# A change to a kernel

A Trainium2 kernel in raw Bass. Each change is traced through the code before it is run; then its result is given, and at the end why.

## The inputs

The reference program's inputs, by name, type and shape:

~~~text
x: float32 [6250, 256]
src: int32 [100000]
dst: int32 [100000]
edge_weight: float32 [100000]
L0_gnn_eps: float32 [1]
L0_gnn_W1: float32 [256, 256]
L0_gnn_b1: float32 [256]
L0_gnn_g1: float32 [256]
L0_gnn_be1: float32 [256]
L0_gnn_W2: float32 [256, 256]
L0_gnn_b2: float32 [256]
L0_gnn_g2: float32 [256]
L0_gnn_be2: float32 [256]
L0_ffn_Wr: float32 [256, 8]
L0_ffn_br: float32 [8]
L0_ffn_ln_g: float32 [8, 256]
L0_ffn_ln_b: float32 [8, 256]
L0_ffn_W1: float32 [8, 256, 1024]
L0_ffn_b1: float32 [8, 1024]
L0_ffn_W2: float32 [8, 1024, 256]
L0_ffn_b2: float32 [8, 256]
L1_gnn_c1_w1: float32 [256, 256]
L1_gnn_c1_b1: float32 [256]
L1_gnn_c1_w2: float32 [256, 256]
L1_gnn_c1_b2: float32 [256]
L1_gnn_c1_g: float32 [256]
L1_gnn_c1_b: float32 [256]
L1_gnn_bn1_g: float32 [256]
L1_gnn_bn1_b: float32 [256]
L1_gnn_c2_w1: float32 [256, 256]
L1_gnn_c2_b1: float32 [256]
L1_gnn_c2_w2: float32 [256, 256]
L1_gnn_c2_b2: float32 [256]
L1_gnn_c2_g: float32 [256]
L1_gnn_c2_b: float32 [256]
L1_gnn_bn2_g: float32 [256]
L1_gnn_bn2_b: float32 [256]
L1_ffn_sW1: float32 [256, 256]
L1_ffn_sb1: float32 [256]
L1_ffn_sW2: float32 [256, 128]
L1_ffn_sb2: float32 [128]
L1_ffn_sW3: float32 [128, 256]
L1_ffn_sb3: float32 [256]
L1_ffn_eW1: float32 [4, 256, 128]
L1_ffn_eb1: float32 [4, 128]
L1_ffn_eW2: float32 [4, 128, 64]
L1_ffn_eb2: float32 [4, 64]
L1_ffn_eW3: float32 [4, 64, 256]
L1_ffn_eb3: float32 [4, 256]
L1_ffn_gW: float32 [256, 4]
L1_ffn_gb: float32 [4]
~~~

## The kernel

This version passes the check below. Parts that the changes do not touch are left out, as marked.

~~~python
from contextlib import ExitStack
import numpy as np
import concourse.bass as bass
from concourse import mybir
F32 = mybir.dt.float32
I32 = mybir.dt.int32
I16 = mybir.dt.int16
BF16 = mybir.dt.bfloat16
ALU = mybir.AluOpType
ACT = mybir.ActivationFunctionType
AX = mybir.AxisListType
P = 128
N = 6250
D = 256
KD = D // P
NB = 50
FULL = N // P
REST = N - FULL * P
BLK = 2 * P
NJ = NB // 2
LAST = N - (NJ - 1) * BLK
EDGES = 100000
SRC, DST, WEIGHT = range(3)
EPT = 784
G = 4
NG = EPT // G
GE = G * P
GR = NG // 2
RING = 7
LEAD = 3
UN = 6
# ... lines 32 to 38 stand in the diff
EPS = 1e-5
E8, H = 8, 1024
KH = H // P
TOK = 256
MT = (2 * N - E8) // TOK + E8
SPARE = MT * TOK
# ... lines 45 to 47 left out
STEPS_MIN = -(-2 * N // (TOK * SLOTS_FFN))
BIG = 1e4
CLAMPED = "node numbers are clamped to 0..N-1 before the ranges are made"
def take(eng, sem, n=1):
    eng.wait_ge(sem, n)
    eng.sem_inc(sem, -n)
def chain(eng, ins, sem):
    ins.then_inc(sem, 1)
    take(eng, sem)
class Chip:
    pass
def stage(nc, fn, name):
    with ExitStack() as ctx:
        tag, used = f"{name}{nc.next_id()}", []
        def sb(what, shape, dt=F32):
            return ctx.enter_context(nc.sbuf_tensor(f"{tag}_{what}", shape, dt))
        def sem(what):
            used.append(nc.alloc_semaphore(f"{tag}_{what}"))
            return used[-1]
# ... lines 67 to 72 left out
def carve(area, start, shape):
    size = int(np.prod(shape))
    v = area[:, start:start + size]
    if len(shape) == 2:
        v = v.rearrange("p (a b) -> p a b", b=shape[1])
    if len(shape) == 3:
        v = v.rearrange("p (a b c) -> p a b c", b=shape[1], c=shape[2])
# ... lines 80 to 83 left out
def prepare(nc, c, a):
    def run(block, sb, sem):
        af = flat(c.A)
        names = ("src", "dst", "edge_weight")
        order = (DST, SRC, WEIGHT)
        size = 2 * GE
        raw = [af[0:GR, i * size:(i + 1) * size] for i in range(3)]
        raw = [raw[0].bitcast(I32), raw[1].bitcast(I32), raw[2]]
        at = 3 * size + ZERO
        turned = [af[0:GR, at + i * size:at + (i + 1) * size] for i in range(3)]
        src_half = af[0:GR, PROW + 2 * P:PROW + 2 * P + GE].bitcast(I16)
        hi_i = af[:, 2 * EPT:3 * EPT].bitcast(I32)
# ... lines 96 to 146 stand in the diff
            pool.affine_select(out=c.ident[:], in_=c.ident[:], compare_op=ALU.not_equal, fill=1.0,
                               base=0, pattern=[[-1, P]], channel_multiplier=1).then_inc(consts, 1)
            pool.affine_select(out=c.upper[:], in_=c.upper[:], compare_op=ALU.is_gt, fill=0.0,
                               base=0, pattern=[[1, P]], channel_multiplier=-1).then_inc(consts, 1)
            pool.iota(c.iota[:], pattern=[[1, P]], base=0, channel_multiplier=0,
                      allow_small_or_imprecise_dtypes=True).then_inc(consts, 1)
            pool.iota(c.node[:], pattern=[[P, NB]], base=0, channel_multiplier=1,
# ... lines 154 to 164 stand in the diff
            for n, i in enumerate(order):
                pe.wait_ge(floats, n + 1)
                for h in range(2):
                    for j in range(G):
# ... lines 169 to 174 stand in the diff
            dve.memset(raw[DST][:, GE:2 * GE], N - 1).then_inc(pads, 1)
            dve.memset(raw[SRC][:, GE:2 * GE], 0).then_inc(v, 1)
            dve.memset(raw[WEIGHT][:, GE:2 * GE], 0.0).then_inc(v, 1)
            dve.memset(c.X[:, FULL:NB, :], 0.0).then_inc(v, 1)
            dve.memset(c.prow, 0.0).then_inc(v, 1)
# ... lines 180 to 188 stand in the diff
            take(dve, v, 2)
# ... lines 190 to 201 stand in the diff
                    dve.wait_ge(list_turned, n * 2 + h + 1)
                    dve.tensor_copy(c.edges[:, i, h * GR * G:(h + 1) * GR * G].rearrange("p (g j) -> p j g", j=G),
                                    c.ps[i * 2 + h][:, 0:GR * G].rearrange("p (j g) -> p j g", j=G)).then_inc(list_copied, 1)
            take(dve, list_copied, 6)
            dve.wait_ge(floats, 3)
            dve.wait_ge(consts, 5)
            row_of, other = c.row_of, c.other
            local = c.edges[:, DST, :].rearrange("p (g t) -> p g t", t=G)
            first = c.dst_ranges[:].rearrange("p (g w) -> p g w", w=2)[:, :, 0]
            tt(c.not_after[:], c.ones[:], c.upper[:], ALU.subtract).then_inc(v, 1)
            dve.tensor_copy(hi_i, c.edges[:, SRC, :]).then_inc(v, 1)
            ts(row_of, c.edges[:, SRC, :], float(NB), None, ALU.mult).then_inc(v, 1)
            take(dve, v, 3)
            chain(dve, ts(hi_i, hi_i, P.bit_length() - 1, None, ALU.logical_shift_right), v)
# ... lines 216 to 222 stand in the diff
    stage(nc, run, "prepare")
def load_w(eng, c, slot, w_dram):
    eng.dma_start(c.w[slot][:], w_dram.rearrange("(k p) n -> p k n", p=P)).then_inc(c.w_in[slot], 16)
def lanes_of(c, h):
    return flat(c.T)[:, MSG:MSG + LR * GE // 2].bitcast(I16).rearrange("p (h e) -> p h e", h=LR)[:, h % LR, :]
def load_lane(eng, c, g, h):
    eng.dma_start(lanes_of(c, h), c.src_dram[bass.ds(g * GE, GE)][None, :].to_broadcast([P, GE])).then_inc(c.lane_in[h], 16)
def scattered_sum(nc, c, a):
    LOOPS, TAIL = NG // UN, NG % UN
    NS = UN * G
    assert NS % COPIES == 0 and UN % 2 == 0 and UN % LR == 0
    def run(block, sb, sem):
        tf = flat(c.T)
        msg = carve(tf, 0, (LR * G, D))
        at = MSG + LR * GE // 2
        same = [carve(tf, at + h * GE, (G, P)) for h in range(LR)]
        at += LR * GE
        picks = [carve(tf, at + s * GE, (G, P)) for s in range(3)]
        at += 3 * GE
        coef = [tf[:, at + s * GE:at + (s + 1) * GE] for s in range(3)]
        minus_mean = sb("minus_mean", [P, NB])
        seen, moved = sb("seen", [P, G]), sb("moved", [P, G])
        goal, idx = sb("goal", [P, LR, G]), sb("idx", [P, LR, G], I32)
        rest = sb("rest", [P, G])
        out, mix = [c.ps[0:2], c.ps[2:4]], c.ps[4:7]
        rings = lambda name: [sem(f"{name}{h}") for h in range(LR)]
        three = lambda name: [sem(f"{name}{s}") for s in range(3)]
        v, small = sem("v"), sem("small")
        lane_free, same_free, goal_ready = (rings(n) for n in ("lane_free", "same_free", "goal_ready"))
        pick_ready, pick_free = three("pick_ready"), three("pick_free")
        mixed, mix_free, coef_ready, coef_free = (three(n) for n in ("mixed", "mix_free", "coef_ready", "coef_free"))
# ... lines 254 to 260 stand in the diff
        late_act = late[-10:]
        def centre(act, tiles):
            for t in tiles:
                act.activation(c.X[:, t, :], c.X[:, t, :], ACT.Identity, bias=minus_mean[:, t:t + 1]).then_inc(centred, 1)
        def tiles_of(eng, g):
            _, (lo, hi) = nc.values_load_multi_w_load_instructions(
                c.dst_ranges[0:1, bass.ds(g * 2, 2)], engines=[eng], min_val=0, max_val=FULL + 1,
                skip_runtime_bounds_check_because=CLAMPED)
            return nc.s_assert_within(lo, 0, FULL, skip_runtime_bounds_check_because=CLAMPED), hi
        def within(b):
            return nc.s_assert_within(b, 0, FULL, skip_runtime_bounds_check_because=CLAMPED)
        def in_order(eng, ahead_of, now, between=lambda: None):
# ... lines 273 to 278 left out
            for g in range((LOOPS - 1) * UN, NG):
                if g + 1 < NG:
                    ahead_of((g + 1) // UN, (g + 1) % UN)
                now(g // UN, g % UN)
        @block.sync
        def _(sp):
            def lane(i, h):
                take(sp, lane_free[h % LR])
# ... lines 287 to 301 stand in the diff
                for h in range(UN):
                    lane(i, h)
            for h in range(TAIL):
                lane(LOOPS, h)
            sp.wait_ge(cols, 1)
            for lo, w, at in ((0, KD, 0), (KD * E8, KD, KD), (2 * KD * E8, KH, 2 * KD)):
                sp.dma_start(c.expert_dram[:, :, at:at + w].rearrange("e p w -> p e w"),
                             c.pcol[:, P + lo:P + lo + E8 * w].rearrange("p (e w) -> p e w", w=w)).then_inc(record_out, 16)
            sp.wait_ge(record_out, 48)
        @block.gpsimd
        def _(pool):
            def add_rows(i, h):
                take(pool, msg_ready[h % LR])
                for j in range(G):
                    at, n = h * G + j, h * G + j - COPIES
# ... lines 317 to 320 left out
                    else:
                        pool.wait_ge(c.blanked[at % COPIES], 16)
                    pool.sem_inc(msg_free[n // G % LR], 1)
                    pool.indirect_dma_start(c.sum_dram[at % COPIES],
# ... lines 325 to 336 left out
        def _(act):
# ... lines 338 to 347 left out
            def now(i, h):
# ... lines 349 to 355 left out
                act.copy(idx[:, r, :], goal[:, r, :])
# ... lines 357 to 372 left out
            if COPIES < G:
                act.sem_inc(msg_free[LR - 1], G - COPIES)
# ... lines 375 to 377 left out
        def _(pe):
# ... lines 379 to 384 left out
            def rows_of(b, s, p, first):
                take(pe, coef_ready[p])
                for j in range(G):
                    mm = pe.matmul(out[s][j // 2][:, j % 2 * D:(j % 2 + 1) * D], coef[p][:, j * P:(j + 1) * P], tile_at(c.X, b),
                                   start=(first and j % 2 == 0), stop=True, skip_group_check=True)
# ... lines 390 to 392 left out
            def now(i, h):
                s = h % 2
                lo, hi = tiles_of(mybir.EngineType.PE, i * UN + h)
                take(pe, out_free[s])
                rows_of(lo, s, s, True)
                with pe.If(lo + 1 < hi):
                    with pe.Fori(lo + 1, hi) as b:
                        mix_picks(h, 2)
# ... lines 401 to 407 stand in the diff
        @block.vector
        def _(dve):
            tt, ts = dve.tensor_tensor, dve.tensor_scalar
            def lane_firsts(i, h):
                g, r = i * UN + h, h % LR
                lane = lanes_of(c, h)
                dve.wait_ge(c.lane_in[h], i * 16 + 16)
                take(dve, same_free[r])
                for j in range(G):
                    ins = dve.scalar_tensor_tensor(same[r][:, j, :], lane[:, j * P:(j + 1) * P], c.edges[:, SRC, bass.ds(g * G + j, 1)],
# ... lines 418 to 420 left out
                chain(dve, dve.tensor_reduce(seen[:], same[r], AX.X, ALU.add), v)
                chain(dve, dve.scalar_tensor_tensor(moved[:], seen[:], 1.5, c.other[:, bass.ds(g * G, G)], ALU.is_gt, ALU.mult), v)
                tt(goal[:, r, :], moved[:], c.row_of[:, bass.ds(g * G, G)], ALU.add).then_inc(goal_ready[r], 1)
            def pick(g, s, key):
                take(dve, pick_free[s])
                for j in range(G):
                    ins = ts(picks[s][:, j, :], c.iota[:], key(j), c.edges[:, WEIGHT, bass.ds(g * G + j, 1)], ALU.is_equal, ALU.mult)
                ins.then_inc(pick_ready[s], 1)
            def ahead_of(i, h):
                lane_firsts(i, h)
                g = i * UN + h
                pick(g, h % 2, lambda j: c.edges[:, DST, bass.ds(g * G + j, 1)])
            def now(i, h):
                g = i * UN + h
                lo, hi = tiles_of(mybir.EngineType.DVE, g)
                with dve.If(lo + 1 < hi):
                    with dve.Fori(lo + 1, hi) as b:
                        skip = nc.s_assert_within(b - lo, 1, FULL, skip_runtime_bounds_check_because=CLAMPED)
                        chain(dve, ts(rest[:], c.edges[:, DST, bass.ds(g * G, G)], c.first[:, bass.ds(skip, 1)], None, ALU.subtract), v)
# ... lines 440 to 447 left out
            def means(tiles, n):
                at = slice(tiles[0], tiles[-1] + 1)
                for t in tiles:
                    stat_tile(dve, c, t)
                dve.drain().then_inc(v, 1)
                take(dve, v)
                chain(dve, tt(minus_mean[:, at], c.st[:, at, 1], c.st[:, at, 4], ALU.add), v)
# ... lines 455 to 461 stand in the diff
                means(late, 1)
                for t in late:
                    if t not in late_act:
                        ts(c.X[:, t, :], c.X[:, t, :], minus_mean[:, t:t + 1], None, ALU.add).then_inc(centred, 1)
                finish_stats(dve, go, done, c, v)
                dve.sem_inc(scaled, 1)
                dve.wait_ge(c.eps_in, 16)
                chain(dve, ts(c.eps[:], c.eps[:], 1.0, None, ALU.add), v)
                dve.wait_ge(par_turned, 2)
                dve.tensor_copy(c.pcol[:], c.ps[7][:, 0:2 * P]).then_inc(cols, 1)
            in_order(dve, ahead_of, now, statistics)
    stage(nc, run, "scattered_sum")
def stat_tile(dve, c, t):
    return dve.bn_stats(c.st[:, bass.ds(t, 1), :].rearrange("p a s -> p (a s)"), tile_at(c.X, t))
# ... lines 476 to 489 left out
def finish_stats(dve, act_go, act_done, c, v, at=slice(0, NB)):
    begin_stats(dve, act_go, c, v, at)
    finish_roots(dve, act_done, c, v, at)
def norm_block(act, c, out, j):
    for q in range(2):
        t = j * 2 + q
        ins = act.activation(out[:, q, :], tile_at(c.X, t), ACT.Identity,
                             bias=c.shift[:, bass.ds(t, 1)], scale=c.rstd[:, bass.ds(t, 1)])
    return ins
def norm_tile(dve, out, c, t, scale):
    return dve.tensor_scalar(out, tile_at(c.X, t), c.mean[:, bass.ds(t, 1)], scale[:, bass.ds(t, 1)],
# ... lines 501 to 504 left out
def segment_sum(nc, c, edges, take_from, add_to, ranges, next_slot, next_w):
    def run(block, sb, sem):
# ... lines 507 to 509 left out
        idx, edge = sb("idx", [P, RING, G], I32), sb("edge", [P, RING, 3, G])
        acc = c.ps[0:3]
# ... lines 512 to 515 left out
        v, zero = sem("v"), sem("zero")
        def node_tiles(eng, g):
            _, (lo, hi) = nc.values_load_multi_w_load_instructions(
                ranges[0:1, bass.ds(g * 2, 2)], engines=[eng], min_val=0, max_val=FULL + 1, skip_runtime_bounds_check_because=CLAMPED)
            return nc.s_assert_within(lo, 0, FULL, skip_runtime_bounds_check_because=CLAMPED), hi
# ... lines 521 to 533 left out
        def _(act):
            def fetch(g, h):
                chain(act, act.copy(edge[:, h], edges[:, :, bass.ds(g * G, G)]), copied)
                act.sem_inc(keys_ready[h], 1)
                act.copy(idx[:, h, :], edge[:, h, take_from, :]).then_inc(idx_ready[h], 1)
# ... lines 539 to 573 left out
        def _(dve):
            def matrices(h, skip, s):
                cols = c.iota[:][:, None, :].to_broadcast([P, G, P])
# ... lines 577 to 582 left out
            def add(b, s):
                take(dve, summed[s])
                cols = c.T[:, :, bass.ds(b * P, P)]
# ... lines 586 to 635 left out
    at = c.pat[name][0] + skip
# ... lines 637 to 676 left out
def summed_product(nc, c, w, w_ready, bias, gamma, beta):
    CH = 2
    NC = -(-NJ // CH)
    RC = 4 if COPIES == 3 else 3
    def run(block, sb, sem):
# ... lines 682 to 684 left out
        part = [carve(flat(c.A), r * COPIES * CH * BLK * KD, (COPIES, CH * BLK * KD)) for r in range(RC)]
# ... lines 686 to 689 left out
        turned, in_t, prod, out_free = pair(sem, "turned"), sem("in_t"), pair(sem, "prod"), pair(sem, "out_free")
# ... lines 691 to 706 left out
        def _(act):
            def copy(j):
                s = j % 2
                take(act, turned[s])
                act.sem_inc(row_free[s], 1)
                if j % CH == CH - 1:
                    act.sem_inc(part_free[j // CH % RC], 1)
                act.copy(cols_block(c, j), turn[s][:].rearrange("p (k n) -> p k n", k=KD)).then_inc(in_t, 1)
# ... lines 715 to 727 left out
        def _(pe):
            def turn_sum(j):
# ... lines 730 to 736 left out
                mm.then_inc(turned[s], 1)
# ... lines 738 to 867 left out
def norm_to_rows(nc, c, residual):
    def run(block, sb, sem):
# ... lines 870 to 872 left out
        ready, free, turned, v = pair(sem, "ready"), pair(sem, "free"), pair(sem, "turned"), sem("v")
# ... lines 874 to 884 left out
        def _(pe):
            def turn_cols(j, s):
# ... lines 887 to 891 left out
                mm.then_inc(turned[s], 1)
# ... lines 893 to 916 left out
def message_rows(nc, c, w, w_ready, b_dram, from_x):
    def run(block, sb, sem):
# ... lines 919 to 921 left out
        rows = c.A
# ... lines 923 to 925 left out
        row_ready, turned, col_ready, col_free = (pair(sem, n) for n in ("row_ready", "turned", "col_ready", "col_free"))
        prod, out_free, added = pair(sem, "prod"), pair(sem, "out_free"), sem("added")
        @block.sync
        def _(sp):
            sp.dma_start(bias[:], b_dram[None, :].to_broadcast([P, D])).then_inc(w_in, 16)
            sp.wait_ge(w_in, 16)
            with sp.Fori(0, NJ) as j:
                take(sp, stored)
                sp.dma_start(c.h_dram[bass.ds(j * BLK, BLK), :].rearrange("(t p) d -> p t d", p=P),
                             rows[:, bass.ds(j * 2, 2), :]).then_inc(h_out, 16)
# ... lines 936 to 954 left out
        def _(pe):
            def turn_rows(s):
                take(pe, row_ready[s])
                turn_to_cols(pe, c, row[s], turn[s]).then_inc(turned[s], 1)
# ... lines 959 to 972 left out
        def _(dve):
            def copy(s):
                take(dve, turned[s])
                take(dve, col_free[s])
                dve.sem_inc(row_free[s], 1)
                dve.tensor_copy(col[s][:], turn[s][:].rearrange("p (k n) -> p k n", k=KD)).then_inc(col_ready[s], 1)
            def add(j, s):
                take(dve, prod[s])
                dve.sem_inc(col_free[s], 1)
                for q in range(2):
                    dve.tensor_tensor(tile_at(rows, j * 2 + q), out[s][:, q * D:(q + 1) * D], bias[:], ALU.add).then_inc(kept, 1)
# ... lines 984 to 1003 left out
def router(nc, c, a, wr_name, br_name, ne, moe):
    HB, HR = 5, 3
    XC = 10
    def run(block, sb, sem):
# ... lines 1008 to 1014 left out
        top, total, p1, p2, first, q1, q2 = small[:7]
# ... lines 1016 to 1018 left out
        row_ready, turned, col_ready, col_free, lg_ready = (pair(sem, n) for n in ("row_ready", "turned", "col_ready", "col_free", "lg_ready"))
# ... lines 1020 to 1029 left out
        lane_i, full, over = (sb(n, sh, dt) if moe else None
# ... lines 1031 to 1040 left out
        def _(sp):
            sp.dma_start(wr[:], a[wr_name].rearrange("(k p) n -> p k n", p=P)).then_inc(w_in, 16)
            sp.dma_start(br[:], a[br_name][None, :].to_broadcast([P, ne])).then_inc(w_in, 16)
            sp.wait_ge(w_in, 32)
            if moe:
# ... lines 1046 to 1050 left out
                for k in range(2):
                    y = token_rows(c, k).rearrange("(p t) d -> p t d", t=NB)
                    sp.dma_start(y[REST:P, FULL:NB, :], c.A[REST:P, FULL:NB, :]).then_inc(x_out, 16)
                    sp.dma_start(y[0:REST, FULL + 1, :], c.A[0:REST, FULL + 1, :]).then_inc(x_out, 16)
# ... lines 1055 to 1105 left out
        def _(pe):
            def turn_rows(s):
                take(pe, row_ready[s])
                turn_to_cols(pe, c, row[s], turn[s]).then_inc(turned[s], 1)
# ... lines 1110 to 1118 left out
            if moe:
                take(pe, rank_go)
                pe.matmul(c.ps[4][:, 0:n3], c.upper[:], cand.rearrange("p t e -> p (t e)"), start=True, stop=True)
                pe.matmul(c.ps[5][:, 0:n3], c.ones[:], cand.rearrange("p t e -> p (t e)"), start=True, stop=True).then_inc(rank_done, 1)
# ... lines 1123 to 1131 left out
        def _(dve):
            tt, ts = dve.tensor_tensor, dve.tensor_scalar
            finish_stats(dve, go, done, c, v)
            if moe:
                chain(dve, tt(scale2[:], c.rstd[:], c.rstd[:], ALU.mult), v)
                chain(dve, tt(scale2[:], scale2[:], c.var[:], ALU.mult), v)
                ts(scale2[:], scale2[:], EPS, None, ALU.add).then_inc(go, 1)
# ... lines 1139 to 1143 left out
            def copy(s):
                take(dve, turned[s])
                dve.sem_inc(row_free[s], 1)
                if not moe:
                    take(dve, col_free[s])
                chain(dve, dve.tensor_copy(col[s][:], turn[s][:].rearrange("p (k n) -> p k n", k=KD)), v)
                dve.sem_inc(col_ready[s], 1)
                if not moe:
                    dve.sem_inc(in_t, 1)
# ... lines 1153 to 1234 left out
            ts(lane_i[:], idx_i[:], P - 1, None, ALU.bitwise_and).then_inc(v, 1)
            ts(idx_i[:], idx_i[:], P.bit_length() - 1, None, ALU.logical_shift_right).then_inc(v, 1)
# ... lines 1237 to 1262 left out
            dve.tensor_copy(c.out_idx[:], full[:]).then_inc(v, 1)
            ts(over[:], full[:], float(SPARE + TOKEN_ROWS), -float(TOKEN_ROWS), ALU.is_ge, ALU.mult).then_inc(v, 1)
# ... lines 1265 to 1269 left out
def expert_ffn(nc, c, a):
# ... lines 1271 to 1273 left out
    def run(block, sb, sem):
        tf, af = flat(c.T), flat(c.A)
# ... lines 1276 to 1286 left out
        turn, ph, py = c.ps[0], c.ps[1:3], c.ps[3:5]
# ... lines 1288 to 1291 left out
        turned, xe_ready, h_ready, g_ready, y_read = (sem(n) for n in ("turned", "xe_ready", "h_ready", "g_ready", "y_read"))
        v, y_sum = sem("v"), sem("y_sum")
        @block.sync
        def _(sp):
            def load(i, s):
# ... lines 1297 to 1301 left out
                sp.dma_start(b2[s], one(a["L0_ffn_b2"]).to_broadcast([P, D])).then_inc(slot_in[s], 16)
# ... lines 1303 to 1346 left out
        def _(pe):
            def turn_x(q, s):
                pe.wait_ge(rows_in[s], q * 32 + 32)
                turn_to_cols(pe, c, xs[s], turn).then_inc(turned, 1)
# ... lines 1351 to 1418 left out
def combine_message(nc, c, w, w_ready, b_dram):
    PARTS = ((0, 6), (6, 16), (16, 26), (26, 38), (38, 50))
    WIDE = 12
    def run(block, sb, sem):
        bias, one = sb("bias", [P, D]), sb("one", [P, P], BF16)
        pieces, left, third, part = sb("pieces", [P, 2, D], BF16), sb("left", [P, D]), sb("third", [P, D], BF16), sb("part", [P, D])
# ... lines 1425 to 1431 left out
        row_ready, turned, col_ready, row_free, col_free = (pair(sem, n) for n in ("row_ready", "turned", "col_ready", "row_free", "col_free"))
# ... lines 1433 to 1435 left out
        def _(sp):
            def load(n):
                lo, hi = PARTS[n]
                for k in range(2):
                    rows = token_rows(c, k).rearrange("(p t) d -> p (t d)", t=NB)
                    sp.dma_start(y[n % 2][:, k, 0:(hi - lo) * D], rows[:, lo * D:hi * D]).then_inc(y_in[n % 2], 16)
            load(0)
            load(1)
            sp.dma_start(bias[:], b_dram[None, :].to_broadcast([P, D])).then_inc(b_in, 16)
# ... lines 1445 to 1453 left out
        def _(pool):
            tt, ts = pool.tensor_tensor, pool.tensor_scalar
            for n in range(3):
                ts(mask[:, n:n + 1], c.node[:, 0:1], float(n * 32), None, ALU.is_equal).then_inc(made, 1)
# ... lines 1458 to 1462 left out
            ts(part[:], third[:], mask[:, 0:1], None, ALU.mult).then_inc(made, 1)
# ... lines 1464 to 1466 left out
            ts(bias[:], third[:], mask[:, 1:2], None, ALU.mult).then_inc(made, 1)
            take(pool, made, 2)
            tt(part[:], part[:], bias[:], ALU.add).then_inc(made, 1)
            ts(left[:], left[:], mask[:, 2:3], None, ALU.mult).then_inc(made, 1)
            take(pool, made, 2)
            chain(pool, tt(part[:], part[:], left[:], ALU.add), made)
            for q in range(2):
                pool.tensor_copy(pieces[:, q, :], part[:]).then_inc(one_made, 1)
        @block.scalar
        def _(act):
# ... lines 1477 to 1485 left out
            def turn_copy(j):
# ... lines 1487 to 1491 left out
                act.copy(col[s][:], turn[s][:].rearrange("p (k n) -> p k n", k=KD)).then_inc(col_ready[s], 1)
# ... lines 1493 to 1508 left out
        def _(pe):
            def turn_rows(j):
                s = j % 2
                take(pe, row_ready[s])
                turn_to_cols(pe, c, row[s], turn[s]).then_inc(turned[s], 1)
# ... lines 1514 to 1558 left out
def mlp_weights(c, a):
    af = flat(c.A)
# ... lines 1561 to 1579 left out
def last_rows_and_mlp(nc, c, a, out_dram):
    ne, W = EN, 2 * max(hi - lo for lo, hi in TAIL_PARTS)
    def run(block, sb, sem):
        af = flat(c.A)
        loads, (sw1, sw2, sw3, ew1, ew2, ew3) = mlp_weights(c, a)
        bias3 = [carve(af, 2816 + e * D, (D,)) for e in range(EN + 1)]
        lists = [sb(f"lists{s}", [ne, BLK])[:] for s in range(2)]
        h1, e1 = carve(af, 4096, (KD, BLK)), carve(af, 4608, (EN, BLK))
        h2, e2 = carve(af, 5632, (BLK,)), carve(af, 6144, (EP, BLK))
        sum_ = [carve(af, 7424 + s * 2 * D, (2, D)) for s in range(2)]
        row = [carve(af, 8448 + s * 2 * D, (2, D)) for s in range(2)]
        col = [carve(af, 9472 + s * KD * BLK, (KD, BLK)) for s in range(2)]
        logit = carve(af, 10496, (NB, ne))
        prob, cand, pick1, pick2, eid = (carve(af, 6656 + i * W * ne, (W, ne)) for i in range(5))
        small = [carve(af, 7000 + i * W, (W,)) for i in range(7)]
        wr, br = sb("wr", [P, KD, ne]), sb("br", [P, ne])
        up, low, wide, six, seven = c.ps[0:3], c.ps[3:5], c.ps[5], c.ps[6], c.ps[7]
# ... lines 1597 to 1602 left out
        turned, six_free, res_ready = sem("turned"), sem("six_free"), sem("res_ready")
# ... lines 1604 to 1606 left out
        lg_ready, list_ready, list_turned, list_read = (sem(n) for n in ("lg_ready", "list_ready", "list_turned", "list_read"))
# ... lines 1608 to 1610 left out
        gate_rows = carve(af, 12224, (2, EP * P))
        gate_spread = sem("gate_spread")
        wide_ready, e2_ready = sem("wide_ready"), sem("e2_ready")
        stored, written = sem("stored"), sem("written")
        last = len(TAIL_PARTS) - 1
        @block.sync
        def _(sp):
            sp.dma_start(wr[:], a["L1_ffn_gW"].rearrange("(k p) n -> p k n", p=P)).then_inc(w_in, 16)
            sp.dma_start(br[:], a["L1_ffn_gb"][None, :].to_broadcast([P, ne])).then_inc(w_in, 16)
            for view, source in loads:
                sp.dma_start(view, source).then_inc(mlp_in, 16)
            for e in range(EN):
                sp.dma_start(bias3[e], a["L1_ffn_eb3"][e:e + 1, :].to_broadcast([P, D])).then_inc(bias_in, 16)
            sp.dma_start(bias3[EN], a["L1_ffn_sb3"][None, :].to_broadcast([P, D])).then_inc(bias_in, 16)
            for j in range(NJ - 1):
                sp.wait_ge(stored, j + 1)
# ... lines 1627 to 1634 stand in the diff
        def _(pool):
            pool.iota(eid, pattern=[[0, W], [1, ne]], base=0, channel_multiplier=0,
                      allow_small_or_imprecise_dtypes=True).then_inc(made, 1)
            def normalise(blocks):
                for b in blocks:
                    for n, (lo, hi) in enumerate(TAIL_PARTS):
# ... lines 1641 to 1644 left out
                    for q in range(2):
                        t = b * 2 + q
                        ins = pool.tensor_scalar(row[b % 2][:, q, :], c.X[:, t, :], c.rstd[:, t:t + 1], c.shift[:, t:t + 1],
# ... lines 1648 to 1665 left out
        def _(act):
# ... lines 1667 to 1676 left out
            def step(kind, b):
                if kind == "turn":
                    take(act, back[b % 2])
                    act.sem_inc(row_free[b % 2], 1)
                    act.copy(cols_block(c, b), turn_at(b)[:].rearrange("p (k n) -> p k n", k=KD)).then_inc(x_ready[b % 2], 1)
                if kind == "logits":
                    take(act, lg_ready)
                    act.copy(lists[b % 2], lg_at(b)).then_inc(list_ready, 1)
# ... lines 1685 to 1708 left out
            def spread_gates(j):
# ... lines 1710 to 1712 left out
                act.copy(gate_rows.rearrange("p q (e h) -> p q e h", h=EH2),
                         c.gate[:, j * 2:j * 2 + 2, 0:ne][:, :, :, None].to_broadcast([P, 2, ne, EH2])).then_inc(gate_spread, 1)
# ... lines 1715 to 1753 left out
                    step(*steps("D"))
# ... lines 1755 to 1757 left out
        def _(pe):
            def rows_back(b):
# ... lines 1760 to 1767 left out
                mm.then_inc(turned, 1)
            def step(kind, b):
# ... lines 1770 to 1779 left out
                if kind == "list":
# ... lines 1781 to 1785 left out
                    mm.then_inc(list_turned, 1)
# ... lines 1787 to 1860 left out
                    step(*steps("D"))
        @block.vector
        def _(dve):
            tt = dve.tensor_tensor
            top, total, p1, p2, first, q1, q2 = small
# ... lines 1866 to 1982 left out
                    step(*steps("D"))
# ... lines 1984 to 1988 left out
def build(nc, a, out_dram):
    c = Chip()
    c.pat = {}
    at = 0
    for name, rows in (("L0_gnn_b1", 2), ("L0_gnn_g1", 2), ("L0_gnn_be1", 2), ("L0_gnn_b2", 2), ("L0_gnn_g2", 2),
# ... lines 1994 to 1997 left out
        c.pat[name] = (at, rows)
        at += rows
    assert at <= P
    for name, at, rows in (("L0_ffn_ln_g", P, KD * E8), ("L0_ffn_ln_b", P + KD * E8, KD * E8),
                           ("L0_ffn_b1", P + 2 * KD * E8, KH * E8)):
        c.pat[name] = (at, rows)
# ... lines 2004 to 2010 stand in the diff
    with ExitStack() as ctx:
        def sb(name, shape, dt=F32):
            return ctx.enter_context(nc.sbuf_tensor(name, shape, dt))
        c.X, c.A = sb("X", [P, NB, D]), sb("A", [P, NB, D])
        c.T = sb("T", [P, KD, NB * P])
        c.iota, c.first = sb("iota", [P, P]), sb("first", [P, NB])
        c.edges = sb("edges", [P, 3, EPT])
        c.ident, c.upper, c.ones = (sb(n, [P, P]) for n in ("ident", "upper", "ones"))
        c.node, c.mean, c.var, c.rstd, c.shift = (sb(n, [P, NB]) for n in ("node", "mean", "var", "rstd", "shift"))
        c.st = sb("st", [P, NB, 6])
        c.pcol, c.affine, c.eps = sb("pcol", [P, 2 * P]), sb("affine", [P, 2, KD]), sb("eps", [P, 1])
        c.dst_ranges = sb("dst_ranges", [P, NG * 2], I32)
        c.row_of, c.other = flat(c.A)[:, 0:EPT], flat(c.A)[:, EPT:2 * EPT]
        c.not_after, c.blank = sb("not_after", [P, P]), sb("blank", [P, 32], BF16)
# ... lines 2025 to 2030 stand in the diff
        c.last_step = sb("last_step", [P, 1], I32)
        c.in_idx, c.out_idx, c.tile_expert = sb("in_idx", [P, COLS], I32), sb("out_idx", [P, COLS], I32), sb("tile_expert", [P, MT], I32)
        c.w = [sb(f"w{i}", [P, KD, D]) for i in range(2)]
        c.w_in = [nc.alloc_semaphore(f"w_in{i}") for i in range(2)]
        c.ps = [ctx.enter_context(nc.psum_tensor(f"bank{i}", [P, 512], F32)) for i in range(8)]
# ... lines 2036 to 2044 left out
        segment_sum(nc, c, c.edges, SRC, DST, c.dst_ranges, 0, a["L1_gnn_c2_w1"])
# ... lines 2046 to 2048 left out
        segment_sum(nc, c, c.edges, SRC, DST, c.dst_ranges, 1, a["L1_gnn_c2_w2"])
        aggregate_product(nc, c, c.w[1], (c.w_in[1], 48), col("L1_gnn_c2_b2"), col("L1_gnn_c2_g"), col("L1_gnn_c2_b"))
        norm_relu(nc, c, col("L1_gnn_bn2_g"), col("L1_gnn_bn2_b"))
        last_rows_and_mlp(nc, c, a, out_dram)
def kernel(**inputs):
# ... lines 2054 to 2057 left out
    for name, value in inputs.items():
        v = np.ascontiguousarray(value)
        arrays[f"in_{name}"] = v
        args[name] = nc.dram_tensor(f"in_{name}", v.shape, mybir.dt.from_np(v.dtype), kind="ExternalInput").ap()
    out = nc.dram_tensor("out_x", (N, D), F32, kind="ExternalOutput").ap()
# ... lines 2063 to 2065 left out
~~~

## The check

Each version is built for the chip and then run in the instruction-level simulator with its race detector on. The run must end, and the outputs must be finite and agree with the reference within bounds. A version can fail by a data race, a semaphore race, a deadlock, NaN or inf, wrong values, a read of memory that it has not written, or a refusal by the build. The simulator fills memory that was never written with NaN and refuses most reads of bytes that still belong to an earlier tile.

## Change 1, to the kernel above

~~~diff
--- before.py
+++ after.py
@@ -32,7 +32,7 @@
 LR = RG = 3
 COPIES = 3
 MSG = LR * G * D
-X_POOL = 32
+X_PART = 16
 PROW = 6 * 2 * GE + 17 * D
 SUM_ROWS = NB * P + P
 ZERO = 17 * D
@@ -96,51 +96,59 @@
         by_lane = lambda t: t.rearrange("r (h j p) -> r h j p", h=2, j=G)
         by_edge = lambda t: t.rearrange("r (h p j) -> r h j p", h=2, j=G)
         range_f, range_i = sb("range_f", [GR, 2, 2]), sb("range_i", [GR, 2, 2], I32)
-        first_node, spare = sb("first_node", [P, NG]), sb("spare", [P, 1])
+        range_rows = af[0:GR, PROW + 2 * P + GE:PROW + 2 * P + GE + 2 * GR * 2]
+        first_node, spare, zero = sb("first_node", [P, NG]), sb("spare", [P, 1]), sb("zero", [P, 1])
         edges_in = [sem(f"edges_in{i}") for i in range(3)]
         pads, consts, spare_made, floats, made, v = (sem(n) for n in ("pads", "consts", "spare_made", "floats", "made", "v"))
-        list_turned, list_copied, edges_asked = sem("list_turned"), sem("list_copied"), sem("edges_asked")
-        range_ready, range_out, range_in = (sem(n) for n in ("range_ready", "range_out", "range_in"))
-        half_ready, half_out, blank = sem("half_ready"), sem("half_out"), sem("blank")
+        list_turned, list_copied = sem("list_turned"), sem("list_copied")
+        range_ready, range_spread = sem("range_ready"), sem("range_spread")
+        half_ready, half_out, zero_made, blank = sem("half_ready"), sem("half_out"), sem("zero_made"), sem("blank")
         def load_x(eng, lo, hi, part):
             eng.dma_start(c.X[:, lo:hi, :], a["x"][lo * P:hi * P, :].rearrange("(t p) d -> p t d", p=P)).then_inc(c.x_in[part], 16)
         @block.sync
         def _(sp):
             full = EDGES // GE
+            even = (full - GR) // 16 * 16
             for i in order:
                 sp.dma_start(raw[i][0:GR, 0:GE], a[names[i]][0:GR * GE].rearrange("(r e) -> r e", e=GE)).then_inc(edges_in[i], 16)
             for n, i in enumerate(order):
                 e = a[names[i]]
                 sp.wait_ge(pads, n + 1)
-                sp.dma_start(raw[i][0:full - GR, GE:2 * GE],
-                             e[GR * GE:full * GE].rearrange("(r e) -> r e", e=GE)).then_inc(edges_in[i], 16)
+                sp.dma_start(raw[i][0:even, GE:2 * GE],
+                             e[GR * GE:(GR + even) * GE].rearrange("(r e) -> r e", e=GE)).then_inc(edges_in[i], 16)
+                sp.dma_start(raw[i][even:full - GR, GE:2 * GE],
+                             e[(GR + even) * GE:full * GE].rearrange("(r e) -> r e", e=GE)).then_inc(edges_in[i], 16)
                 sp.dma_start(raw[i][full - GR:full - GR + 1, GE:GE + EDGES % GE],
                              e[full * GE:EDGES].rearrange("(r e) -> r e", r=1)).then_inc(edges_in[i], 16)
-            sp.sem_inc(edges_asked, 1)
             sp.dma_start(c.eps[:], a["L0_gnn_eps"][None, :].to_broadcast([P, 1])).then_inc(c.eps_in, 16)
-            sp.wait_ge(range_ready, 1)
-            sp.dma_start(c.range_dram.rearrange("(h r w) -> r h w", h=2, r=GR), range_i[:]).then_inc(range_out, 16)
+            sp.wait_ge(pads, 4)
+            for name, (at, rows) in c.pat.items():
+                ap = a[name]
+                if len(ap.shape) == 2:
+                    ap = ap.rearrange("a b -> (a b)")
+                sp.dma_start(c.prow[at % P:at % P + rows, at // P, :],
+                             ap.rearrange("(r e) -> r e", e=P)).then_inc(c.par_in, 16)
             sp.wait_ge(half_ready, 1)
             sp.dma_start(c.src_dram.rearrange("(h r e) -> r h e", h=2, r=GR),
                          src_half.rearrange("r (h e) -> r h e", h=2)).then_inc(half_out, 16)
-            sp.wait_ge(range_out, 16)
-            sp.dma_start(c.dst_ranges[:], c.range_dram[None, :].to_broadcast([P, NG * 2])).then_inc(range_in, 16)
             sp.wait_ge(half_out, 16)
             for h in range(RG):
                 load_lane(sp, c, h, h)
-            sp.wait_ge(range_in, 16)
         @block.scalar
         def _(act):
-            act.wait_ge(edges_asked, 1)
-            for lo in range(0, X_POOL, 8):
-                load_x(act, lo, lo + 8, lo // 16)
-            act.wait_ge(pads, 4)
-            act.dma_start(c.X[0:REST, FULL, :], a["x"][FULL * P:N, :]).then_inc(c.x_in[3], 16)
+            act.wait_ge(zero_made, 1)
+            act.copy(c.zeros, zero[:, 0:1].to_broadcast([P, ZERO])).then_inc(blank, 1)
+            act.wait_ge(blank, 1)
+            act.wait_ge(c.x_in[1], 16 * (X_PART // 4))
+            for k in range(COPIES):
+                act.dma_start(c.sum_dram[k].rearrange("(p n r) d -> p n (r d)", p=P, r=ZERO // D),
+                              c.zeros[:, None, :].to_broadcast([P, SUM_ROWS * D // P // ZERO, ZERO])).then_inc(c.blanked[k], 16)
         @block.gpsimd
         def _(pool):
             pool.memset(c.ident[:], 0.0).then_inc(made, 1)
             pool.memset(c.upper[:], 1.0).then_inc(made, 1)
             pool.memset(c.ones[:], 1.0).then_inc(made, 1)
+            pool.memset(zero[:], 0.0).then_inc(zero_made, 1)
             pool.iota(spare[:], pattern=[[0, 1]], base=NB * P, channel_multiplier=1,
                       allow_small_or_imprecise_dtypes=True).then_inc(spare_made, 1)
             pool.wait_ge(made, 3)
@@ -154,11 +162,12 @@
                       allow_small_or_imprecise_dtypes=True).then_inc(consts, 1)
             pool.iota(c.first[:], pattern=[[P, NB]], base=0, channel_multiplier=0,
                       allow_small_or_imprecise_dtypes=True).then_inc(consts, 1)
-            for lo in range(X_POOL, FULL, 4):
-                load_x(pool, lo, lo + 4, 2)
-            pool.memset(c.zeros, 0.0).then_inc(blank, 1)
+            for lo in range(0, FULL, 4):
+                load_x(pool, lo, lo + 4, min(lo // X_PART, 2))
+            pool.wait_ge(pads, 4)
+            for lo, hi in ((0, 96), (96, REST)):
+                pool.dma_start(c.X[lo:hi, FULL, :], a["x"][FULL * P + lo:FULL * P + hi, :]).then_inc(c.x_in[3], 16)
             pool.wait_ge(consts, 5)
-            pool.wait_ge(blank, 1)
         @block.tensor
         def _(pe):
             pe.wait_ge(consts, 1)
@@ -169,6 +178,9 @@
                         mm = pe.transpose(c.ps[i * 2 + h][:, j * GR:(j + 1) * GR], by_lane(turned[i])[:, h, j, :],
                                           c.ident[0:GR, 0:GR])
                     mm.then_inc(list_turned, 1)
+                if n == 1:
+                    pe.wait_ge(range_ready, 1)
+                    pe.matmul(c.ps[6][:, 0:NG * 2], c.ones[0:GR, :], range_rows, start=True, stop=True).then_inc(range_spread, 1)
         @block.vector
         def _(dve):
             tt, ts = dve.tensor_tensor, dve.tensor_scalar
@@ -180,9 +192,12 @@
             dve.memset(c.blank[:], 0.0).then_inc(v, 1)
             take(dve, v, 5)
             dve.sem_inc(pads, 3)
-            dve.wait_ge(edges_in[DST], 48)
+            dve.wait_ge(edges_in[DST], 64)
             dve.tensor_copy(by_lane(turned[DST]), by_edge(raw[DST])).then_inc(floats, 1)
-            dve.wait_ge(floats, 1)
+            dve.wait_ge(edges_in[SRC], 64)
+            dve.tensor_copy(by_lane(turned[SRC]), by_edge(raw[SRC])).then_inc(floats, 1)
+            dve.wait_ge(floats, 2)
+            dve.tensor_copy(src_half, turned[SRC]).then_inc(half_ready, 1)
             keys = turned[DST].rearrange("r (h e) -> r h e", h=2)
             dve.tensor_reduce(range_f[:, :, 0], keys, AX.X, ALU.min).then_inc(v, 1)
             dve.tensor_reduce(range_f[:, :, 1], keys, AX.X, ALU.max).then_inc(v, 1)
@@ -190,12 +205,15 @@
             chain(dve, ts(range_f[:], range_f[:], 0.0, float(N - 1), ALU.max, ALU.min), v)
             chain(dve, ts(range_f[:, :, 1], range_f[:, :, 1], float(P), None, ALU.add), v)
             chain(dve, dve.tensor_copy(range_i[:], range_f[:]), v)
-            ts(range_i[:], range_i[:], P.bit_length() - 1, None, ALU.logical_shift_right).then_inc(range_ready, 1)
-            dve.wait_ge(edges_in[SRC], 48)
-            dve.tensor_copy(by_lane(turned[SRC]), by_edge(raw[SRC])).then_inc(floats, 1)
-            dve.wait_ge(floats, 2)
-            dve.tensor_copy(src_half, turned[SRC]).then_inc(half_ready, 1)
-            dve.wait_ge(edges_in[WEIGHT], 48)
+            chain(dve, ts(range_i[:], range_i[:], P.bit_length() - 1, None, ALU.logical_shift_right), v)
+            chain(dve, dve.tensor_copy(range_f[:], range_i[:]), v)
+            dve.wait_ge(consts, 1)
+            for h in range(2):
+                tt(range_rows.rearrange("k (h r w) -> k h r w", h=2, w=2)[:, h],
+                   range_f[:, h, None, :].to_broadcast([GR, GR, 2]), c.ident[0:GR, 0:GR, None].to_broadcast([GR, GR, 2]), ALU.mult).then_inc(v, 1)
+            take(dve, v, 2)
+            dve.sem_inc(range_ready, 1)
+            dve.wait_ge(edges_in[WEIGHT], 64)
             dve.tensor_copy(by_lane(turned[WEIGHT]), by_edge(raw[WEIGHT])).then_inc(floats, 1)
             for n, i in enumerate(order):
                 for h in range(2):
@@ -216,7 +234,8 @@
             chain(dve, dve.scalar_tensor_tensor(row_of, hi_i, float(1 - P * NB), row_of, ALU.mult, ALU.add), v)
             dve.wait_ge(spare_made, 1)
             ts(other, row_of, -1.0, spare[:, 0:1], ALU.mult, ALU.add).then_inc(v, 1)
-            dve.wait_ge(range_in, 16)
+            dve.wait_ge(range_spread, 1)
+            chain(dve, dve.tensor_copy(c.dst_ranges[:], c.ps[6][:, 0:NG * 2]), v)
             ts(first_node[:], first, float(P), None, ALU.mult).then_inc(v, 1)
             take(dve, v, 2)
             chain(dve, tt(local, local, bcast(first_node[:], G), ALU.subtract), v)
@@ -254,7 +273,7 @@
         fetched, out_free = pair(sem, "fetched"), pair(sem, "out_free")
         msg_ready, msg_free = rings("msg_ready"), rings("msg_free")
         added = [sem(f"added{n}") for n in range(NS)]
-        par_in, par_turned, cols, record_out = sem("par_in"), sem("par_turned"), sem("cols"), sem("record_out")
+        par_turned, cols, record_out = sem("par_turned"), sem("cols"), sem("record_out")
         scaled = sem("scaled")
         go, done, mean_ready, centred = sem("go"), sem("done"), pair(sem, "mean_ready"), sem("centred")
         early, late = range(0, FULL // 2), range(FULL // 2, NB)
@@ -287,15 +306,6 @@
                 load_lane(sp, c, i * UN + h, h)
             load_w(sp, c, 0, a["L0_gnn_W1"])
             load_w(sp, c, 1, a["L0_gnn_W2"])
-            for name, (at, rows) in c.pat.items():
-                ap = a[name]
-                if len(ap.shape) == 2:
-                    ap = ap.rearrange("a b -> (a b)")
-                sp.dma_start(c.prow[at % P:at % P + rows, at // P, :],
-                             ap.rearrange("(r e) -> r e", e=P)).then_inc(par_in, 16)
-            for k in range(COPIES):
-                sp.dma_start(c.sum_dram[k].rearrange("(p n r) d -> p n (r d)", p=P, r=ZERO // D),
-                             c.zeros[:, None, :].to_broadcast([P, SUM_ROWS * D // P // ZERO, ZERO])).then_inc(c.blanked[k], 16)
             for h in range(LR, UN):
                 lane(0, h)
             with sp.Fori(1, LOOPS) as i:
@@ -401,7 +411,7 @@
                         rows_of(within(b), s, 2, False)
                 pe.matmul(out[s][1][0:32, 2 * D - 1:2 * D], c.blank[:], c.blank[:, 0:1], start=False, stop=True,
                           skip_group_check=True).then_inc(fetched[s], 1)
-            pe.wait_ge(par_in, 16 * len(c.pat))
+            pe.wait_ge(c.par_in, 16 * len(c.pat))
             for w in range(2):
                 pe.transpose(c.ps[7][:, w * P:w * P + P], c.prow[:, w, :], c.ident[:]).then_inc(par_turned, 1)
             in_order(pe, ahead_of, now, lambda: pe.wait_ge(centred, NB))
@@ -455,7 +465,7 @@
                 chain(dve, ts(minus_mean[:, at], minus_mean[:, at], -0.5, None, ALU.mult), v)
                 dve.sem_inc(mean_ready[n], 1)
             def statistics():
-                for part, n in ((0, 2), (1, X_POOL // 8 - 2), (2, (FULL - X_POOL) // 4), (3, 1)):
+                for part, n in ((0, X_PART // 4), (1, X_PART // 4), (2, (FULL - 2 * X_PART) // 4), (3, 2)):
                     dve.wait_ge(c.x_in[part], 16 * n)
                     if part == 1:
                         means(early, 0)
@@ -1627,8 +1637,9 @@
                 sp.dma_start(out_dram[j * BLK:(j + 1) * BLK, :].rearrange("(t p) d -> p t d", p=P),
                              c.X[:, j * 2:j * 2 + 2, :]).then_inc(written, 16)
             sp.wait_ge(stored, NJ)
-            sp.dma_start(out_dram[FULL * P:N, :], c.X[0:REST, FULL, :]).then_inc(written, 16)
-            sp.wait_ge(written, 16 * NJ)
+            for lo, hi in ((0, 96), (96, REST)):
+                sp.dma_start(out_dram[FULL * P + lo:FULL * P + hi, :], c.X[lo:hi, FULL, :]).then_inc(written, 16)
+            sp.wait_ge(written, 16 * (NJ + 1))
             sp.wait_ge(w_in, 32)
             sp.wait_ge(mlp_in, 16 * len(loads))
         @block.gpsimd
@@ -2004,7 +2015,6 @@
     c.h_dram = nc.dram_tensor("h_rows", (NB * P, D), F32).ap()
     c.xn_dram = nc.dram_tensor("xn_rows", (TOKEN_ROWS, D), F32).ap()
     c.y2_dram = nc.dram_tensor("y2_rows", (SPARE + 2 * TOKEN_ROWS, D), F32).ap()
-    c.range_dram = nc.dram_tensor("ranges", (NG * 2,), I32).ap()
     c.sum_dram = [nc.dram_tensor(f"node_sums{k}", (SUM_ROWS, D), F32).ap() for k in range(COPIES)]
     c.src_dram = nc.dram_tensor("src_lanes", (NG * GE,), I16).ap()
     c.expert_dram = nc.dram_tensor("expert_cols", (E8, P, 2 * KD + KH), F32).ap()
@@ -2025,6 +2035,7 @@
         c.zeros = flat(c.A)[:, 6 * GE:6 * GE + ZERO]
         c.prow = carve(flat(c.A), PROW, (2, P))
         c.x_in, c.eps_in = [nc.alloc_semaphore(f"x_in{i}") for i in range(4)], nc.alloc_semaphore("eps_in")
+        c.par_in = nc.alloc_semaphore("par_in")
         c.lane_in = [nc.alloc_semaphore(f"lane_in{h}") for h in range(UN)]
         c.blanked = [nc.alloc_semaphore(f"blanked{k}") for k in range(COPIES)]
         c.gate, c.pick = sb("gate", [P, NB, 5]), sb("pick", [P, NB, 2])
~~~

### Trace

1. The diff, hunk by hunk.
 - Constants: `X_POOL = 32` becomes `X_PART = 16`.
 - `prepare` names: `range_rows` is a new slice of `c.A`, `zero` a [P, 1] tile; semaphores `range_spread` and `zero_made` come in, `edges_asked`, `range_out`, `range_in` go.
 - Sync: four edge DMAs per list instead of three; the `c.prow` loads move here; the ranges no longer pass through DRAM.
 - Scalar: fills `c.zeros`, then starts the three `c.sum_dram` blanking DMAs.
 - Pool: memset of `zero`, all loads of `c.X`, the last tile in two pieces.
 - Tensor: one matmul into `c.ps[6]`.
 - Vector: `edges_in` waits of 64, the SRC copy earlier, the diagonal products, `range_ready`, and later `c.dst_ranges` copied from `c.ps[6]` on semaphore `v`.
 - `scattered_sum`: `par_in` becomes `c.par_in`, two DMA loops go, the x_in counts change.
 - Last stage: final output tile in two DMAs. Build: `c.range_dram` goes, `c.par_in` comes.

2. Layout of `c.A`, which holds 12800 fp32 words per partition. GE = 512, so `raw` covers 0..3072, `c.zeros` 3072..7424, `turned` 7424..10496, `c.prow` 10496..10752, `src_half` 10752..11264. GR = 98, so `range_rows` covers 11264..11656. `row_of`, `other` and `hi_i` end at 2352. Does any new region overlap a live one? None does.

3. Edge loads. `full` = 195, `full - GR` = 97, `even` = 96. The DMAs fill rows 0..98 of the first half, then rows 0..96, row 96, and 160 words of row 97 of the second half. That is 4 × 16 = 64 for each list, equal to each `dve.wait_ge(edges_in[...], 64)`. The pad memsets cover the rest of row 97, and `sp.wait_ge(pads, n + 1)` follows them. Counts agree.

4. Parameters. Is `c.prow` cleared before the loads land in it? `dve.memset(c.prow, 0.0).then_inc(v, 1)` is one of five increments taken by `take(dve, v, 5)`; `dve.sem_inc(pads, 3)` follows, and with the DST memset pads reaches 4, which SP awaits. PE later waits `16 * len(c.pat)` on `c.par_in`, allocated outside the stage. Ordered by those lines.

5. Blanking. Pool writes `zero` and increments `zero_made`; Scalar waits on it, copies the broadcast into `c.zeros`, waits `blank` 1, then issues DMAs. The shape is [P, 3, 4352], since 6528 × 256 / 128 / 4352 = 3. `act.wait_ge(c.x_in[1], 64)` needs four increments: `lo` = 16, 20, 24, 28 give part 1. Pool issues those without waiting on Scalar, so no cycle. The add in the next stage still waits `c.blanked[...]`, 16.

6. Node rows. FULL = 48, REST = 106. Parts 0, 1 and 2 get four DMAs each and part 3 two; `statistics` waits for 4, 4, (48 − 32) / 4 = 4, and 2. The part 3 loads follow `pool.wait_ge(pads, 4)`, hence the memset of `c.X[:, FULL:NB, :]`. Agreed.

7. Diagonal product. `range_f` is rewritten from the shifted integers under `chain`, and `consts` 1 covers `c.ident`. Element [k, h, r, w] is range_f[k, h, w] × ident[k, r]. The matmul contracts 98 partitions with ones, giving column 196h + 2r + w, which is group g = 98h + r at 2g + w, the layout of `c.dst_ranges`. The 392 columns are 1568 bytes, inside one 2 KiB bank. Banks 0 to 5 hold the transposes (`i * 2 + h`), so bank 6 has no other user here. The values are small integers, so the sums carry no rounding concern.

8. Can PE and Vector block each other? Vector raises floats to 2, then `range_ready`, then floats to 3, before its first `list_turned` wait. PE needs floats 1, floats 2, `range_ready`, floats 3 in that order. No cycle. `c.ones` was memset before `pool.wait_ge(made, 3)`, which precedes the first `consts` increment that PE awaits.

9. `v` near the reductions: two `then_inc(v, 1)` with `take(dve, v, 2)`, then chains with nothing pending, then two products and `take(dve, v, 2)`. The value returns to 0 before `dve.sem_inc(range_ready, 1)`. That part is clean.

10. `v` near the end of the stage needs the same care. The lines in order are:
 - `chain(dve, dve.scalar_tensor_tensor(row_of, ...), v)`, leaving v = 0;
 - `ts(other, row_of, ...).then_inc(v, 1)`, not taken;
 - `dve.wait_ge(range_spread, 1)`;
 - `chain(dve, dve.tensor_copy(c.dst_ranges[:], c.ps[6][:, 0:NG * 2]), v)`;
 - `ts(first_node[:], first, ...).then_inc(v, 1)`;
 - `take(dve, v, 2)`.
 Is the wait inside the `chain` met only by the copy? `take` is `wait_ge(sem, 1)` followed by −1. The increment of `other` is still outstanding, so when it lands v = 1 and the wait passes without the copy. Before the change, `other` and `first_node` were the only two increments and `take(dve, v, 2)` collected both; the read of `first` was ordered by `range_in`.

11. Consequence. `first` is a strided view of `c.dst_ranges`, the very tensor that the copy writes. After the early pass, `ts(first_node[:], first, ...)` is issued with no completion of the copy awaited. The totals balance (three increments, three taken), so nothing hangs; the later `take(dve, v, 2)` collects the copy and `first_node` too late for the read. Does the Vector queue order close it? The Trainium skill's VectorE page says the DRAIN between ops does not make a same-engine read after write safe. So the write and the read of `c.dst_ranges` are unordered. It does not depend on the schedule: the copy is always behind `other`.

12. Data race or semaphore race? The two increments come from one engine in queue order, with the earlier one meeting threshold 1, much as `floats` is counted up while PE waits for lower values. The wait is thus tied to `other`, and what lacks an order is the memory access. A checker that objects to the copy's increment beside the `-1` of `take` could name it a semaphore race instead; that is the less likely label.

13. Remaining place: the output tail makes 24 DMAs in the loop plus 2, so 26 × 16, and `16 * (NJ + 1)` with NJ = 25 agrees.

14. Weighing. Layout, counts, bank 6 and the moved DMAs close. The one fault is the `chain` on `v` with the increment of `other` pending, so `first_node` reads `c.dst_ranges` while its copy is not awaited. It is met on every schedule, in the first stage. The forecast is a data race on `c.dst_ranges`.

Verdict before the run: it fails with a data race (chance of passing: 5 in 100).

### Result

The version failed with a data race.

~~~text
RaceCondition: Single-core race (core 0)
READ(dst_ranges) without proper synchronization with prior op WRITE(dst_ranges) which is DVE instruction #32, but this READ is only synchronized with DVE instructions through #31.
Prior Instruction I-245 : DVE TensorCopy wait:S[prepare49_range_spread]>=1 out=[dt.int32@dst_ranges_set:[[392, 128], [1, 392]]] in=[dt.float32@bank6_set:[[512, 128], [1, 392]]]  update:S[prepare49_v]++1
Current Instruction I-248 : DVE TensorScalarPtr out=[dt.float32@prepare49_first_node_set:[[196, 128], [1, 196]]] in=[dt.int32@dst_ranges_set:[[392, 128], [2, 196]], 128] op0=AluOpType.mult reverse0=False op1=AluOpType.bypass reverse1=False apply_transpose=False is_tensor_scalar_addr=False is_scalar_tensor_tensor=False is_tensor_tensor_scan=False negate_second_output=False  update:S[prepare49_v]++1
~~~

## Trying a fix

Steps 10 and 11 found this fault. I-245 is their copy into `dst_ranges`, DVE #32; I-248 is the `first_node` read, synchronized only through #31, since the pending increment of `other` met the wait on `v`. Both increments must be taken before that read.

~~~diff
--- before.py
+++ after.py
@@ -236,7 +236,7 @@
             ts(other, row_of, -1.0, spare[:, 0:1], ALU.mult, ALU.add).then_inc(v, 1)
             dve.wait_ge(range_spread, 1)
-            chain(dve, dve.tensor_copy(c.dst_ranges[:], c.ps[6][:, 0:NG * 2]), v)
-            ts(first_node[:], first, float(P), None, ALU.mult).then_inc(v, 1)
+            dve.tensor_copy(c.dst_ranges[:], c.ps[6][:, 0:NG * 2]).then_inc(v, 1)
             take(dve, v, 2)
+            chain(dve, ts(first_node[:], first, float(P), None, ALU.mult), v)
             chain(dve, tt(local, local, bcast(first_node[:], G), ALU.subtract), v)
     stage(nc, run, "prepare")
~~~

`take(dve, v, 2)` now stands between the copy and the read, and a count of 2 needs both `other` and the copy. The `chain` then covers `first_node` before `local` is rewritten, and `v` again ends at 0 with three increments taken. No memory or semaphore is added. The remaining risk is a second fault hidden behind this early stop, in the moved blanking and parameter DMAs or in left-out lines; the printed counts speak against one. Chance of passing: 84 in 100.

The patched version passed the check.

The pass bears out the cause, and the patch cures it: the copy is awaited before `first_node` reads `dst_ranges`; no hunk was tested alone, nor was the patched version run on a chip. "Both increments must be taken" is too strong: a semaphore of the copy's own would order the read without counting `other`. In the failed version `first_node` already waited for `other`, whose increment met the wait on `v`; the patch makes it wait for the copy too, and keeps the change's matmul spread.

## Why change 1 failed

The deciding rule is on the Trainium skill's VectorE page: DRAIN does not make a same-engine read after write safe. Its measurements show stale reads, including the tail of a tile just written, so on a chip such a read can be stale too; this pair was not run there. Before the change, `dve.wait_ge(range_in, 16)` waited for the DMA that filled `c.dst_ranges`, so an untaken increment on `v` did no harm.

The trace in hindsight. The forecast was right, and steps 10 and 11 decided it. Recounted: 4 × 16 = 64 for each edge list; 6528 × 256 / 128 / 4352 = 3; 392 columns are 1568 bytes; 26 × 16 matches NJ + 1 = 26. Step 12's doubt is settled by the message, which reports a READ against a WRITE: the copy's increment is ordered after the one that the wait counted, so it is no semaphore race. Step 5's blanking wait stands on a partly left-out loop.

To carry over. When an instruction is put into a stretch where a counting semaphore still has an untaken increment, check which increments can meet each wait on it; a balanced total does not show that the new write was awaited before its read.
